# A change to a kernel

A Trainium2 kernel in raw Bass. Each change is traced through the code before it is run; then its result is given, and at the end why.

## The kernel

This version passes the check below. Parts that the changes do not touch are left out, as marked.

~~~python
import concourse.bass as bass
from concourse import mybir
from contextlib import ExitStack
P = 128
SG = 8
def network(nc, a, out, N, E):
    fp32, i32, bf16 = mybir.dt.float32, mybir.dt.int32, mybir.dt.bfloat16
    ALU, ACT = mybir.AluOpType, mybir.ActivationFunctionType
    AX = mybir.AxisListType.X
    PE_ = mybir.EngineType.PE
    SP_ = mybir.EngineType.SP
    DVE_, ACT_ = mybir.EngineType.DVE, mybir.EngineType.Activation
    D = a["x"].shape[1]
    ED = a["edge_attr_32"].shape[1]
    R0 = a["L0_gnn_weight"].shape[0]
    R3 = a["L3_gnn_W_r"].shape[0]
    NR = a["L3_gnn_rule_ids"].shape[0]
    TE = -(-E // P)
    TN = -(-N // P)
    SLOTS = -(-(TE + TN - 1) // (2 * SG)) * 2 * SG
    G = SLOTS // SG
    SC = -(-SLOTS // P)
    NT = TN + 1
    assert NT % 2 == 0 and SLOTS - (TE + TN - 1) <= 1 and G % 2 == 0
    M = NT // 2
    C = NT * D
# ... lines 27 to 30 left out
    with ctx:
# ... lines 32 to 41 left out
        table1_d = dram("table1", (NT * P, D))
        table2_d = dram("table2", (NT * P, D))
        table3_d = dram("table3", (NT * P, R3 * 2 * D))
# ... lines 45 to 47 left out
        W = D + 1
        PIECES = (16, 16, 12, 8)
        FIRST = [sum(PIECES[:c]) for c in range(len(PIECES))]
        START = [SG * f for f in FIRST]
        ROWS_OF = [SG * n for n in PIECES]
        flat = sb("flat", [P, SLOTS * D])
        values = flat[:, 0:2 * P * W].rearrange("p (s d) -> p s d", d=W)
        taken = [0]
        def early(rows_, shape, dt=fp32):
# ... lines 57 to 59 left out
            x = flat[0:rows_, taken[0]:taken[0] + n]
            taken[0] += n
            assert taken[0] <= SLOTS * (D - 3)
            if dt != fp32:
                x = x.bitcast(dt)
            if len(shape) == 1:
                return x
# ... lines 67 to 72 stand in the diff
        iota_slot = sb("iota_slot", [P, SC])
        iota_tile = sb("iota_tile", [P, SC])
        iota_p = sb("iota_p", [P, 1])
        iota_node = sb("iota_node", [P, NT])
        zeros = sb("zeros", [P, 512])
        fill_i = early(1, [2 * P], i32)
        zero_i = early(1, [P], i32)
# ... lines 80 to 90 left out
        wr3 = sb("wr3", [P, R3, D])
# ... lines 92 to 96 left out
        rule_ids = sb("rule_ids", [NR, 1], i32)
        rule_rows = sb("rule_rows", [NR, D])
# ... lines 99 to 101 left out
        rel_key = sb("rel_key", [P, R3, D])
        def row(name, t0=0, t1=NT):
# ... lines 104 to 117 left out
        tile_idx1 = early(P, [TE], i32)
        tile_idx3 = sb("tile_idx3", [P, TE], i32)
# ... lines 120 to 124 left out
        uvT = sb("uvT", [P, 3 * C])
# ... lines 126 to 139 left out
        TG = -(-TE // SG)
        TRING = PLACES // SG
# ... lines 142 to 145 left out
        oh = sb("oh", [P, 2, SG, P])
# ... lines 147 to 152 left out
        msg = sb("msg", [P, 2, SG, D])
# ... lines 154 to 163 left out
        ps = ctx.enter_context(nc.psum_tensor("ps", [P, 4096], fp32))
        acc = ps[:, 0:2048]
# ... lines 166 to 179 left out
        assert TN % CH == 0 and src_oh_at + BINS * BIN <= taken[0] and (2 * PICK + PICK) * P <= M * P
        src_oh = flat[:, src_oh_at:src_oh_at + BINS * BIN].bitcast(bf16).rearrange("p (q t k) -> p q t k", q=BINS, t=CH)
# ... lines 182 to 187 left out
        drop = sb("drop", [1, 1])
        drop_b = sb("drop_b", [P, 1])
        rescale = sb("rescale", [P, NT])
# ... lines 191 to 197 stand in the diff
        wqk = early(P, [2 * NR])
        bqk = early(P, [NR])
# ... lines 200 to 205 left out
        assert 8 < M <= 16 and M * P + 2 * NR * M <= 2048
        def pair(name):
            return paired[:, PAIRS.index(name), :]
# ... lines 209 to 211 left out
        assert all((SHIFT + PITCH * n) // 512 == (SHIFT + PITCH * n + W - 1) // 512 for n in range(NT)) and SHIFT + PITCH * NT <= 2048
        mixed = acc[:, SHIFT:SHIFT + PITCH * NT].rearrange("p (t d) -> p t d", d=PITCH)
        QR = D + NR
# ... lines 215 to 217 left out
        KEPT = (PIECES[LAST - 1] * SG) * W
        assert KEPT + WIDE - W + ROWS_OF[LAST] * WIDE <= 2 * P * W
        padded = flat[:, KEPT + WIDE - W:KEPT + WIDE - W + ROWS_OF[LAST] * WIDE]
# ... lines 221 to 232 left out
        def s(name):
            if name not in S:
                S[name] = sem(name)
            return S[name]
        for name in ("init", "const", "scratch", "x_in", "weights", "dst_in", "dve"):
            s(name)
        tile_gat = [s(f"tiles_gathered{b}") for b in range(TRING)]
# ... lines 240 to 244 left out
        assert G % RING == 0
# ... lines 246 to 252 left out
        def slot_places(engine, g):
            return loaded(engine, slot_row[0:1, g, 1, :], (PLACES - 1) * W)
        def slot_places3(engine, g):
            return loaded(engine, slot_row[0:1, g, 2, :], (PLACES - 1) * 2 * D)
        def tiles_in(k):
            return min(SG, TE - k * SG)
# ... lines 259 to 270 stand in the diff
            for g in range(G):
                step(g, g % RING, G - g)
        BIG, FAR = 1e38, 2.0 ** 20
        def chunk(eng, c, step):
            for lg in range(PIECES[c]):
                step(FIRST[c] + lg, lg, lg % RING, PIECES[c] - lg)
        def summed(c, lg, left):
# ... lines 278 to 281 left out
            if c == 2:
                once = PIECES[c] - RING
                return [FIRST[c - 1] + lg] if lg < once else [FIRST[c - 1] + once + 2 * (lg - once) + k for k in range(2)]
            return [FIRST[c - 1] + 2 * lg + k for k in range(2)] if 2 * lg < PIECES[c - 1] else []
        def half_of(c, lg, b, left, k):
            return b % 2 if c < 2 or (c == 2 and left > RING) else k
        assert PIECES == (16, 16, 12, 8) and sum(PIECES) == G and SC == 4 and RING == 4
# ... lines 289 to 293 left out
        for q in range(2):
            hf = slice(q * D, (q + 1) * D)
# ... lines 296 to 318 left out
        def _(sp):
# ... lines 320 to 327 left out
            for j, name in enumerate(("src", "edge_type_16", "edge_type_8")):
                sp.dma_start(tile_pack[:, j, 0:SC - 1, :], a[name][0:(SC - 1) * P * P].rearrange("(c p k) -> p c k", p=P, k=P)).then_inc(s("tiles_in"), 16)
                sp.dma_start(tile_pack[0:TE - 1 - (SC - 1) * P, j, SC - 1, :],
                             a[name][(SC - 1) * P * P:full].rearrange("(p k) -> p k", k=P)).then_inc(s("tiles_in"), 16)
                sp.dma_start(tile_pack[TE - 1 - (SC - 1) * P:TE - (SC - 1) * P, j, SC - 1, 0:ELAST], a[name][full:E].unsqueeze(0)).then_inc(s("tiles_in"), 16)
            dflat = dst_d.rearrange("t k -> (t k)")
            sp.dma_start(dflat[1:E + 1].rearrange("(p k) -> p k", k=E // 16), a["dst"].rearrange("(p k) -> p k", k=E // 16)).then_inc(s("scratch"), 16)
            for j, name in enumerate(("src", "dst", "edge_type_16", "edge_type_8")):
                sp.dma_start(pack_d[0:TE - 1, j * P:(j + 1) * P], a[name][0:full].rearrange("(t k) -> t k", k=P)).then_inc(s("scratch"), 16)
                sp.dma_start(pack_d[TE - 1:TE, j * P:j * P + ELAST], a[name][full:E].unsqueeze(0)).then_inc(s("scratch"), 16)
# ... lines 338 to 341 left out
            def table_out(l, n, b, table):
                sp.wait_ge(s("tabA"), NT * l + n + 1)
                sp.wait_ge(s("tabB"), NT * l + n + 1)
                sp.dma_start(table[bass.ds(n * P, P), :], stage[:, b, :]).then_inc(tab[b], 16)
# ... lines 346 to 353 left out
            sp.dma_start(ea_d[E:TE * P, :].rearrange("n d -> (n d)").unsqueeze(0), zeros[0:1, :].unsqueeze(1).broadcast_to([1, (TE * P - E) * ED // 512, 512])).then_inc(s("ea_scratch"), 16)
# ... lines 355 to 364 left out
            def plain_table(src_, table, signal, count):
                for k, (t0, t1) in enumerate(HALVES):
                    sp.wait_ge(s(signal), count + k)
                    sp.dma_start(table[t0 * P:t1 * P, :].rearrange("(t p) d -> p t d", p=P), part(src_, t0, t1)).then_inc(s("plain_table_out"), 16)
            def src_in(q, b):
                first = (q + 1) * 2 * SG + 2 * SG - PICK
                sp.dma_start(src_row[:, b], src_d[first:first + PICK, :].rearrange("t k -> (t k)").unsqueeze(0).broadcast_to([P, PICK * P])).then_inc(srcs[b], 16)
# ... lines 372 to 374 left out
            plain_table(h[:], table1_d, "h", 3)
# ... lines 376 to 378 left out
            plain_table(u, table2_d, "plain_table", 1)
# ... lines 380 to 382 left out
            def drow_in(k, g, b):
                sp.wait_ge(s("ohT"), k * G + g + 1)
                sp.dma_start(drow[:, b], drel_d[bass.ds(g * SG, SG), :].rearrange("t k -> (t k)").unsqueeze(0).broadcast_to([P, SG * P])
                             .rearrange("p (s k) -> p s k", s=SG)).then_inc(drows[b], 16)
            sp.wait_ge(s("ea_slot_out"), 16 * SC)
# ... lines 388 to 393 stand in the diff
            sp.wait_ge(s("x_done"), 1)
            sp.dma_start(out[0:HALVES[0][1] * P, :].rearrange("(t p) d -> p t d", p=P), part(xs, *HALVES[0])).then_inc(s("stored"), 16)
            sp.wait_ge(s("x_done"), 2)
# ... lines 397 to 400 left out
        def _(pool):
            nc.gpsimd.iota(iota_n[:], pattern=[[1, P]], base=0, channel_multiplier=0, allow_small_or_imprecise_dtypes=True).then_inc(s("const"), 1)
# ... lines 403 to 407 left out
            nc.gpsimd.memset(ident[:], 0.0).then_inc(s("ident0"), 1)
            pool.wait_ge(s("ident0"), 1)
            nc.gpsimd.affine_select(out=ident[:], in_=ident[:], compare_op=ALU.not_equal, fill=1.0, base=0,
# ... lines 411 to 413 left out
            pool.dma_start(dflat[0:1].unsqueeze(0), fill_i[0:1, 0:1]).then_inc(s("scratch_fill"), 16)
            pool.dma_start(dflat[E + 1:(TE + 1) * P].unsqueeze(0), fill_i[0:1, 0:(TE + 1) * P - E - 1]).then_inc(s("scratch_fill"), 16)
# ... lines 416 to 419 left out
            for c in range(SC):
                n = min(P, SLOTS - START[c])
                at_ = bass.IndirectOffsetOnAxis(ap=slot_ti[0:n, c:c + 1], axis=0)
# ... lines 423 to 433 stand in the diff
                if g >= TRING:
                    pool.wait_ge(s("used"), g - TRING + 3 + 3)
                gather_tiles(0, g, table0_d.rearrange("n (r d) -> (n r) d", d=D), lambda p: got0[:, p, 0:D], tile_idx0)
                if g in TAKE_EA:
# ... lines 438 to 441 left out
                    nc.gpsimd.indirect_dma_start(ea_rows[0:ROWS_OF[c], :], None, ea_d.rearrange("(t e) d -> t (e d)", e=P),
                                                 bass.IndirectOffsetOnAxis(ap=slot_ti[0:ROWS_OF[c], c:c + 1], axis=0)).then_inc(s("ea_taken"), 16)
            pool.wait_ge(s("weights"), NW)
            nc.gpsimd.indirect_dma_start(rule_rows[:], None, a["L3_gnn_rule_emb"][:, :],
                                         bass.IndirectOffsetOnAxis(ap=rule_ids[:, 0:1], axis=0)).then_inc(s("rule_rows"), 16)
            pool.wait_ge(s("plain_table_out"), 32)
            for g in range(TG):
                if g >= TRING:
                    pool.wait_ge(s("used"), G + g - TRING + 3 + 3)
                gather_tiles(1, g, table1_d[:, :], lambda p: got0[:, p, 0:D], tile_idx1)
            pool.wait_ge(s("plain_table_out"), 64)
            for g in range(TG):
# ... lines 454 to 466 stand in the diff
                gather_tiles(3, k, table3_d.rearrange("n (r d) -> (n r) d", d=2 * D), lambda p: got3[:, p, :], tile_idx3)
        @block.vector
        def _(dve):
            V = nc.vector
            chain = [0]
            def link(ins):
                chain[0] += 1
                ins.then_inc(s("dve"), 1)
                dve.wait_ge(s("dve"), chain[0])
# ... lines 476 to 482 left out
            def stage_free(eng, l, n):
                before = l * len(range(n % 4, NT, 4)) + n // 4
                if before:
                    eng.wait_ge(tab[n % 4], 16 * before)
            def table_half(n):
                dve.wait_ge(s("tab_ps"), 2 * n + 1)
                stage_free(dve, 0, n)
                V.tensor_copy(stage[:, n % 4, 0:512], acc[:, (n % 2) * 1024:(n % 2) * 1024 + 512]).then_inc(s("tabA"), 1)
            sums, squares = [0], [0]
            def centred(x, t0, t1):
                link(V.tensor_reduce(mean[:, t0:t1], part(x, t0, t1), AX, ALU.add))
                link(V.tensor_scalar(mean[:, t0:t1], mean[:, t0:t1], 1.0 / D, None, ALU.mult))
                V.tensor_tensor(part(v, t0, t1), part(x, t0, t1), mean[:, t0:t1].unsqueeze(2).broadcast_to([P, t1 - t0, D]), ALU.subtract).then_inc(s("centred"), 1)
            def deviation(between=None):
# ... lines 497 to 500 left out
                V.tensor_scalar(var[:], var[:], 1.0 / D, EPS, ALU.mult, ALU.add).then_inc(s("var"), 1)
# ... lines 502 to 508 left out
            def rectified():
                deviation()
                for t0, t1 in HALVES:
                    V.scalar_tensor_tensor(part(h, t0, t1), part(v, t0, t1), 0.0, each(std, t0, t1), ALU.max, ALU.mult).then_inc(s("h"), 1)
# ... lines 513 to 531 left out
            V.tensor_scalar(slot_n128[:], slot_n[:], float(P), None, ALU.mult).then_inc(s("slot_t"), 1)
# ... lines 533 to 537 left out
            dve.wait_ge(s("tiles_in"), 16 * 9)
# ... lines 539 to 568 left out
            def segment_bounds():
# ... lines 570 to 585 left out
                V.tensor_reduce(low_T[:], aux[0:2 * SC, 1024:1024 + P], AX, ALU.min).then_inc(s("bounds"), 1)
# ... lines 587 to 599 left out
            def onehots(g, b):
                for j in range(SG):
                    last = V.tensor_scalar(oh[:, b, j, :], iota_n[:], drel[:, bass.ds(g * SG + j, 1)], None, ALU.is_equal)
                last.then_inc(s("oh"), 1)
            def onehots_T(k, g, b):
                dve.wait_ge(drows[b], (k * G // 2 + 1) * 16 + (g - b) * 8)
                V.tensor_scalar(ohT[:, b], drow[:, b], iota_p[:, 0:1], None, ALU.is_equal).then_inc(s("ohT"), 1)
# ... lines 607 to 621 left out
            def picked(q, b):
                dve.wait_ge(s("src_used"), BINS + TN // CH * (q + 1))
                first = ((q + 1) * 2 * SG + 2 * SG - PICK) % PLACES
                V.tensor_reduce(got0[:, first:first + PICK, 0:D], picked_ps[b].rearrange("p k a d -> p k d a"), AX, ALU.add).then_inc(s("picked"), 1)
# ... lines 626 to 645 left out
            def blocks(name, ps_):
                for q in range(2):
                    hf = slice(q * D, (q + 1) * D)
# ... lines 649 to 654 left out
            V.tensor_reduce(rel_sum[:], wr3[:], AX, ALU.add).then_inc(s("rel_sum"), 1)
# ... lines 656 to 671 left out
            for q in range(2):
                hf = slice(q * D, (q + 1) * D)
# ... lines 674 to 681 left out
            for q in range(2):
                hf = slice(q * D, (q + 1) * D)
# ... lines 684 to 704 left out
            for t0, t1 in HALVES:
                V.tensor_tensor(part(u, t0, t1), part(tiles(acc), t0, t1), each(rcnt, t0, t1), ALU.mult).then_inc(s("u"), 1)
# ... lines 707 to 717 left out
            for k, (t0, t1) in enumerate(HALVES):
                dve.wait_ge(s("node_mm"), 5 + k)
                V.tensor_copy(part(u, t0, t1), part(tiles(acc), t0, t1)).then_inc(s("plain_table"), 1)
# ... lines 721 to 723 left out
            for k, (t0, t1) in enumerate(HALVES):
                dve.wait_ge(s("node_mm"), 9 + k)
                V.tensor_tensor(part(pre2, t0, t1), part(pre2, t0, t1), part(tiles(acc), t0, t1), ALU.add).then_inc(s("update_in"), 1)
# ... lines 727 to 735 left out
            def step2(g, b, left):
# ... lines 737 to 739 left out
                if g < TG:
                    tiles_landed(dve, 2, g)
                place = slot_places(DVE_, g)
                for j in range(SG):
                    last = V.tensor_tensor(msg[:, b % 2, j, :], eb[b % 2][:, j * D:(j + 1) * D], got[:, bass.ds(place[j], D)], ALU.add)
# ... lines 745 to 750 left out
            V.tensor_copy(part(u, t0, t1), part(tiles(acc), t0, t1)).then_inc(s("u"), 1)
            for k, (t0, t1) in enumerate(HALVES):
                dve.wait_ge(s("node_mm"), 13 + k)
                V.tensor_tensor(part(v, t0, t1), part(tiles(acc), t0, t1), part(pre2, t0, t1), ALU.add).then_inc(s("silu_in"), 1)
            for k, (t0, t1) in enumerate(HALVES):
                dve.wait_ge(s("node_mm"), 15 + k)
                V.tensor_tensor(part(v, t0, t1), part(tiles(acc), t0, t1), part(h, t0, t1), ALU.add).then_inc(s("centred"), 1)
            deviation(lambda: link(V.tensor_tensor(v, v, row("L2_gnn_gamma"), ALU.mult)))
            for t0, t1 in HALVES:
                link(V.tensor_tensor(part(v, t0, t1), part(v, t0, t1), each(std, t0, t1), ALU.mult))
# ... lines 761 to 766 stand in the diff
                V.tensor_tensor(stage[:, n % 4, :].rearrange("p (r q d) -> p r q d", q=2, d=D)[:, :, 1, :],
                                aux[:, n * D:(n + 1) * D].unsqueeze(1).broadcast_to([P, R3, D]), rel_key[:], ALU.add).then_inc(s("tabA"), 1)
            for k, (t0, t1) in enumerate(HALVES):
                dve.wait_ge(s("node_mm"), 19 + k)
# ... lines 771 to 783 stand in the diff
                V.tensor_copy(rule_e[:, lg * SG:(lg + 1) * SG, :].rearrange(both_halves, q=2), qr_ps[g % 2][:, :, :, D:QR])
                for j in range(SG):
                    last = V.tensor_tensor(msg[:, 0, j, :], qr_ps[g % 2][:, j // 4, j % 4, 0:D], flat[:, bass.ds(place[j] + (RING3 + D), D)], ALU.mult)
                last.then_inc(s("prod"), 1)
                dve.wait_ge(s("prod"), g + 3)
                V.tensor_reduce(base[:, g * SG:(g + 1) * SG], msg[:, 0], AX, ALU.add).then_inc(s("scored"), 1)
            def weights_of(w, b):
                dve.wait_ge(s("used"), 3 * G + w + 1)
                for j in range(SG):
                    last = V.tensor_scalar(oh[:, b % 2, j, :], iota_n[:], drel[:, bass.ds(w * SG + j, 1)], base[:, bass.ds(w * SG + j, 1)], ALU.is_equal, ALU.mult)
                last.then_inc(s("oh"), 1)
            def last_weights_of(k):
                w = FIRST[LAST] + k
                dve.wait_ge(s("used"), 3 * G + (w + 1 if k < 2 else FIRST[LAST] + 2 if k < 4 else w - 1))
                for j in range(SG):
                    last = V.tensor_scalar((oh, ohT)[k % 4 // 2][:, k % 2, j, :], iota_n[:], drel[:, bass.ds(w * SG + j, 1)], base[:, bass.ds(w * SG + j, 1)], ALU.is_equal, ALU.mult)
                last.then_inc(s("oh"), 1)
            def step3(c):
                def step(g, lg, b, left):
                    if left > 1:
                        before3(g + 1, (b + 1) % 2)
# ... lines 805 to 810 stand in the diff
                dve.wait_ge(s("sm_ps"), 4 * c + 1)
                link(V.tensor_tensor(top[0:n], room[0][0:n, 0:P], valid[0:n, c, :], ALU.min))
                link(V.tensor_tensor_scan(fore[0:n], seg_start[0:n, c, :], top[0:n], -BIG, ALU.add, ALU.max))
# ... lines 814 to 831 left out
                V.tensor_tensor(prob[:, 0:n, :], rule_e[:, 0:n, :], scores.unsqueeze(2).broadcast_to([P, n, NR]), ALU.add)
                link(V.tensor_tensor(prob_m[:, 0:n, :], rule_e[:, 0:n, :], room[0][:, 0:n].unsqueeze(2).broadcast_to([P, n, NR]), ALU.add))
# ... lines 834 to 836 left out
                link(V.tensor_reduce(scores, prob[:, 0:n, :], AX, ALU.add))
                if c == LAST:
                    last_weights_of(0)
                if c:
                    dve.wait_ge(s("drop_ps"), c)
                    link(V.tensor_copy(drop_b[:], room[1][:, 0:1]))
                    link(V.scalar_tensor_tensor(rescale[:], held[:, 0, c - 1, :], drop_b[:, 0:1], held[:, 1, c - 1, :], ALU.mult, ALU.add))
                    dve.wait_ge(s("used"), 2 + 3 * G + FIRST[c])
                    link(V.tensor_tensor(mixed[:, :, 0:W], mixed[:, :, 0:W], rescale[:].unsqueeze(2).broadcast_to([P, NT, W]), ALU.mult))
                else:
                    link(V.memset(values[:, :, D:W], 1.0))
                dve.sem_inc(s("mixed"), 1)
            dve.sem_inc(s("scored"), 2)
# ... lines 850 to 855 stand in the diff
                last_weights_of(k)
            dve.wait_ge(s("used"), 2 + 4 * G)
            link(V.tensor_scalar(den[:], mixed[:, :, D], 1e-30, None, ALU.max))
            link(V.reciprocal(den[:], den[:]))
            for t0, t1 in HALVES:
                link(V.tensor_tensor(part(v, t0, t1), mixed[:, t0:t1, 0:D], each(den, t0, t1), ALU.mult))
                V.tensor_tensor(part(v, t0, t1), part(v, t0, t1), row("L3_gnn_bias", t0, t1), ALU.add).then_inc(s("centred"), 1)
            deviation(lambda: link(V.tensor_tensor(v, v, row("L3_gnn_ln_g"), ALU.mult)))
            for t0, t1 in HALVES:
                link(V.tensor_tensor(part(v, t0, t1), part(v, t0, t1), each(std, t0, t1), ALU.mult))
# ... lines 866 to 868 left out
        def _(act):
            A = nc.scalar
            roots, moved, squares = [0], [0], [0]
            def root():
                for t0, t1 in HALVES:
                    squares[0] += 1
                    act.wait_ge(s("centred"), squares[0])
                    A.activation(part(u, t0, t1), part(v, t0, t1), ACT.Square).then_inc(s("squared"), 1)
                roots[0] += 1
                act.wait_ge(s("var"), roots[0])
                A.activation(std[:], var[:], ACT.Sqrt).then_inc(s("std"), 1)
            def take_transposed(dest):
                for m in range(0, M, 4):
                    n = min(4, M - m)
                    act.wait_ge(s("T_ps"), moved[0] + 1)
                    A.copy(dest[:, m:m + n, :], tp[moved[0] % 2][:, 0:n * P].rearrange("p (m k) -> p m k", m=n)).then_inc(s("T_sb"), 1)
# ... lines 885 to 891 left out
            for n in range(NT):
# ... lines 893 to 896 left out
                if n >= EARLY:
                    act.wait_ge(s("tab_ps"), 2 * n + 1)
                    A.copy(stage[:, n % 4, 0:512], acc[:, at_:at_ + 512]).then_inc(s("tabA"), 1)
                act.wait_ge(s("tab_ps"), 2 * n + 2)
                A.copy(stage[:, n % 4, 512:1024], acc[:, at_ + 512:at_ + 1024]).then_inc(s("tabB"), 1)
# ... lines 902 to 921 left out
            for k, (t0, t1) in enumerate(HALVES):
                act.wait_ge(s("elu_in"), 1 + k)
                A.activation(part(v, t0, t1), part(v, t0, t1), ACT.Exp).then_inc(s("elu_exp"), 1)
            root()
            take_transposed(hT)
            def take_ea(g, b):
                act.wait_ge(s("eaT_ps"), g + 3)
                act.wait_ge(s("eb_ps"), g + 1)
                A.copy(eaT[:, b % 2], tp[b % 2][:, 0:2 * P].rearrange("p (q k) -> p q k", q=2)).then_inc(s("eaT_sb"), 1)
            def step2(g, b, left):
# ... lines 932 to 934 left out
                A.activation(msg[:, b % 2], msg[:, b % 2], ACT.Silu).then_inc(s("silu"), 1)
# ... lines 936 to 940 left out
            A.copy(part(u, t0, t1), part(tiles(acc), t0, t1)).then_inc(s("u_second"), 1)
            take_transposed(uT)
            for k, (t0, t1) in enumerate(HALVES):
                act.wait_ge(s("silu_in"), 1 + k)
                A.activation(part(u, t0, t1), part(v, t0, t1), ACT.Silu).then_inc(s("silu_out"), 1)
# ... lines 946 to 948 left out
            take_transposed(hT)
            for n in range(NT):
                act.wait_ge(s("tab_ps"), 2 * NT + n + 1)
# ... lines 952 to 962 stand in the diff
                        to = padded_rows[:, lg * SG:(lg + 1) * SG, 0:D]
                    else:
                        to = values[:, START[c] % (2 * P) + lg * SG:START[c] % (2 * P) + (lg + 1) * SG, 0:D]
# ... lines 966 to 971 stand in the diff
                if c == LAST:
                    act.wait_ge(s("used"), 2 + 3 * G + FIRST[LAST - 1])
                    A.copy(flat[:, KEPT:KEPT + WIDE - W], zeros[:, 0:WIDE - W])
# ... lines 975 to 980 stand in the diff
                    A.activation(drop[:], drop[:], ACT.Exp, scale=float(D) ** -0.5).then_inc(s("drop"), 1)
                A.activation(prob[:, 0:n, :], prob[:, 0:n, :], ACT.Exp, scale=float(D) ** -0.5).then_inc(s("exp_out"), 1)
            root()
        @block.tensor
        def _(pe):
# ... lines 986 to 995 left out
            for c in range(SC):
                last = T.matmul(aux[:, 1024 + c * P:1024 + (c + 1) * P], reach[:, c:c + 1].broadcast_to([P, P]), ident[:], start=True, stop=True)
            last.then_inc(s("reach_row"), 1)
            def node_transposes(src, *ready):
                for m in range(0, M, 4):
# ... lines 1001 to 1004 left out
                    for j in range(m, min(M, m + 4)):
                        last = T.transpose(tp[moved[0] % 2][:, (j - m) * P:(j - m + 1) * P], part(src, 2 * j, 2 * j + 2).rearrange("p t d -> p (t d)"), ident[:])
# ... lines 1007 to 1018 left out
            def table_ps(l, n):
                hf = slice((n % 2) * D, (n % 2) * D + D)
                lhs = hT[hf, n // 2, :]
                if l == 0:
                    at_ = (n % 2) * 1024
                    for r, freed in enumerate(("tabA", "tabB")):
                        if n >= 2:
                            pe.wait_ge(s(freed), n - 1)
                        T.matmul(acc[:, at_ + 512 * r:at_ + 512 * r + 512], lhs, w0[hf].rearrange("p r d -> p (r d)")[:, 512 * r:512 * r + 512], start=True, stop=True).then_inc(s("tab_ps"), 1)
                else:
                    if n >= 4:
                        pe.wait_ge(s("tabB"), NT + n - 3)
                    T.matmul(acc[:, (n % 4) * 512:(n % 4) * 512 + 512], lhs, wr3[hf].rearrange("p r d -> p (r d)"), start=True, stop=True).then_inc(s("tab_ps"), 1)
            def clear_sums():
                for c in range(4):
                    T.matmul(acc[:, 512 * c:512 * c + 512], zeros[:, 0:P], zeros[:], start=True, stop=True, skip_group_check=True)
# ... lines 1035 to 1050 left out
            def gathered_sums(l):
                pitch, shift, width = ((PITCH, SHIFT, W), (D, 0, D))[l]
                def step(g, b, left):
# ... lines 1054 to 1056 left out
                    place = slot_places(PE_, g)
                    pe.wait_ge(s("oh"), l * G + g + 1)
# ... lines 1059 to 1103 left out
            T.transpose(aux[0:2 * SC, 1024:1024 + P], lows[:], ident[:]).then_inc(s("bounds_ps"), 1)
            pe.wait_ge(s("bounds"), 2)
            T.matmul(aux[:, 1536:1536 + 2 * SC], low_T[:].broadcast_to([2 * SC, P]), ident[0:2 * SC, 0:2 * SC], start=True, stop=True).then_inc(s("bounds_ps"), 1)
# ... lines 1107 to 1124 left out
            T.matmul(aux[:, 1664:1664 + NR], wk3[:].rearrange("p q d -> p (q d)"), ruleT[:], start=True, stop=True).then_inc(s("prep_ps"), 1)
            pe.wait_ge(s("prep"), 2)
            T.matmul(aux[:, 1024:1024 + NR], wqT, key_rule[:], start=True, stop=True)
            T.matmul(aux[:, 1024 + NR:1024 + 2 * NR], bq_col.broadcast_to([D, P]), key_rule[0:D, :], start=True, stop=True).then_inc(s("prep_ps"), 1)
# ... lines 1129 to 1137 left out
            pe.wait_ge(s("plain_table"), 2)
# ... lines 1139 to 1158 left out
            def step2(g, b, left):
# ... lines 1160 to 1168 left out
                pe.wait_ge(s("oh"), 2 * G + g + 1)
                pe.wait_ge(s("silu"), g + 1)
                sum_into_nodes(b % 2, n, msg[:, b % 2])
# ... lines 1172 to 1176 left out
            node_products(acc, uT, pair("w23"))
            node_transposes(u, *both("silu_out", 1))
            node_products(acc, uT, pair("w4"))
            node_transposes(h[:], *both("h", 7))
            pe.wait_ge(s("T_sb"), moved[0])
            node_products(aux, hT, pair("wk1"))
            for n in range(NT):
                table_ps(1, n)
            pe.wait_ge(s("tabA"), 2 * NT)
# ... lines 1186 to 1191 stand in the diff
                for j in range(SG):
                    last = T.matmul(qr_ps[g % 2][:, j // 4, j % 4], ohT[:, b % 2, j, :], qn_room[:, bass.ds(n[j] * QR, P)], start=True, stop=True)
                last.then_inc(s("qr_ps"), 1)
            def weigh(w, lw, b, n=None):
                n = n or slot_tiles(PE_, w)
                pe.wait_ge(s("oh"), 3 * G + w + 1)
                pe.wait_ge(s("values"), w + 1)
                for j in range(SG):
                    last = T.matmul(acc[:, bass.ds(n[j] * PITCH + SHIFT, W)], oh[:, b % 2, j, :], values[:, bass.ds(lw * SG + j, 1), :].rearrange("p s d -> p (s d)"),
                                    start=False, stop=True, skip_group_check=True)
                last.then_inc(s("used"), 1)
            def step3(c):
                def step(g, lg, b, left):
# ... lines 1205 to 1210 stand in the diff
            def mix(c):
                n = ROWS_OF[c]
                pe.wait_ge(s("scored"), 2 + FIRST[c] + PIECES[c])
                T.transpose(room[0][0:n, 0:P], base[:, START[c]:START[c] + n], ident[:]).then_inc(s("sm_ps"), 1)
                pe.wait_ge(s("sm"), 3 * c + 1)
                T.transpose(room[1][0:1, 0:n], fore[0:n, P - 1:P], ident[0:n, 0:n])
                T.transpose(room[2][0:1, 0:n], back[0:n, 0:1], ident[0:n, 0:n]).then_inc(s("sm_ps"), 1)
                pe.wait_ge(s("sm"), 3 * c + 2)
                T.matmul(room[3][0:n, 0:1], carry_f[0:1, 0:n], ident[0:1, 0:1], start=True, stop=True)
                T.matmul(room[3][0:n, 1:2], carry_b[0:1, 1:n + 1], ident[0:1, 0:1], start=True, stop=True).then_inc(s("sm_ps"), 1)
                pe.wait_ge(s("sm"), 3 * c + 3)
                T.transpose(room[0][:, 0:n], top[0:n, :], ident[0:n, 0:n]).then_inc(s("sm_ps"), 1)
                if c:
# ... lines 1224 to 1232 stand in the diff
                w = FIRST[LAST] + k
                from_left = loaded(PE_, slot_aside[0:1, 0, k, :], ASIDE)
                at_ = loaded(PE_, slot_aside[0:1, 1, k, :], room_of(NT - 1))
                pe.wait_ge(s("oh"), 3 * G + w + 1)
                pe.wait_ge(s("values"), w + 1)
                for j in range(SG):
                    last = T.matmul(acc[:, bass.ds(at_[j], WIDE)], (oh, ohT)[k % 4 // 2][:, k % 2, j, :],
                                    flat[:, bass.ds(from_left[j] + (KEPT + WIDE - W - ASIDE + (k * SG + j) * WIDE), WIDE)],
                                    start=False, stop=True, skip_group_check=True)
# ... lines 1242 to 1257 left out
~~~

## The check

Each version is built for the chip and then run in the instruction-level simulator with its race detector on. The run must end, and the outputs must be finite and agree with the reference within bounds. A version can fail by a data race, a semaphore race, a deadlock, NaN or inf, wrong values, a read of memory that it has not written, or a refusal by the build. The simulator fills memory that was never written with NaN and refuses most reads of bytes that still belong to an earlier tile. The race detector takes semaphore waits and drains, with what follows from them, as order. Queue order serves between TensorE's matmuls and transposes, except in the row-tile case below; on another engine it does not order a compute instruction's write after an earlier compute instruction's read, whatever the distance. It also counts as data races, when nothing orders them, two engines on one PSUM bank and 32-partition quadrant, reads included; two matmuls from different row tiles of one tiling mode into one bank and quadrant; and two Pool instructions in which different Q7 cores both read or both write the same 16 partitions, the cores being counted from each operand's start partition. A wait on an engine's compute instruction covers its earlier compute instructions. Most reads of SBUF or PSUM bytes last written under another tensor's name are refused, padding included.

## Change 1, to the kernel above

~~~diff
--- before.py
+++ after.py
@@ -67,6 +67,7 @@
             names = "abcd"[:len(shape)]
             return x.rearrange(f"p ({' '.join(names)}) -> p {' '.join(names)}", **dict(zip(names, shape)))
         PLACES = 64
+        WHOLE = (0, 16)
         got = early(P, [PLACES * W])
         ident = sb("ident", [P, P])
         iota_n = sb("iota_n", [P, P])
@@ -191,7 +192,24 @@
         den = sb("den", [P, NT])
         prob = uvT[:, 0:P * NR].rearrange("p (s r) -> p s r", r=NR)
         prob_m = uvT[:, P * NR:2 * P * NR].rearrange("p (s r) -> p s r", r=NR)
+        assert WHOLE[1] <= PIECES[0] and 2 * WHOLE[1] <= 2 * P // R3 and 2 * P * NR + 2 * WHOLE[1] * D <= 2 * C
+        ahead3 = uvT[:, 2 * P * NR:2 * P * NR + 2 * WHOLE[1] * D].rearrange("p (t d) -> p t d", d=D)
+        oh_room = oh.rearrange("p b j k -> p (b j k)")
+        typeT = oh_room[:, 0:2 * P].rearrange("p (c k) -> p c k", c=2)
+        sides3 = oh_room[:, 256:256 + 2 * R3 * D].rearrange("p (q r d) -> p q r d", q=2, d=D)
+        type3_room = oh_room[:, 1280:1280 + 2 * P]
+        type3 = type3_room[:, 0:2 * WHOLE[1] * R3].rearrange("p (t r) -> p t r", r=R3)
+        aheadT3 = oh_room[:, 1536:1536 + 2 * P].rearrange("p (b k) -> p b k", b=2)
+        type3_i = oh_room[:, 1792:1792 + 2 * WHOLE[1]].bitcast(i32).rearrange("p (k q) -> p k q", q=2)
+        sel = oh_room[:, 1824:1832]
+        of_eight = oh_room[:, 1840:1856]
+        rel_one = oh_room[:, 1856:1856 + D]
+        h_room = h.rearrange("p t d -> p (t d)")
+        rel_rows = h_room[:, 0:16 * D].rearrange("p (c d) -> p c d", d=D)
+        wk1_both = h_room[:, 16 * D:16 * D + P]
+        assert R3 * 16 == P
         RING3 = 2 * P * W
+        got3 = flat[:, RING3:RING3 + PLACES * 2 * D].rearrange("p (t d) -> p t d", d=2 * D)
         assert RING3 + PLACES * 2 * D <= SLOTS * (D - 3) and 2 * P * NR <= C
         PAIRS = ("wk1", "w1a", "w1b", "w3a", "wq", "wl", "wr", "w23", "w4", "centre")
         paired = early(P, [len(PAIRS), P])
@@ -259,12 +277,14 @@
         PICKS = 22
         def picks_of(k):
             return PICK if k % 2 and 1 <= k // 2 <= PICKS else 0
+        def ahead_of(l, k):
+            return 2 if l in (0, 3) and k < WHOLE[l // 3] else 0
+        def fetched(l, k):
+            return tiles_in(k) - ahead_of(l, k) - (picks_of(k) if l == 1 else 0)
         def tiles_landed(eng, l, k):
             b = k % TRING
-            def gathered_in(n, q):
-                return tiles_in(q) - (picks_of(q) if n == 1 else 0)
-            of_layers = sum(gathered_in(n, q) for n in range(l) for q in range(b, TG, TRING))
-            eng.wait_ge(tile_gat[b], 16 * (of_layers + sum(gathered_in(l, q) for q in range(b, k + 1, TRING))))
+            of_layers = sum(fetched(n, q) for n in range(l) for q in range(b, TG, TRING))
+            eng.wait_ge(tile_gat[b], 16 * (of_layers + sum(fetched(l, q) for q in range(b, k + 1, TRING))))
         EARLY = 6
         TAKE_EA = (12, 22, 32, 42)
         def groups(eng, step):
@@ -388,6 +408,7 @@
             for g in range(G):
                 drow_in(0, g, g % 2)
                 ea_in(g, g % 2)
+            plain_table(h[:], table1_d, "h", 7)
             tables_out(1, table3_d)
             for g in range(G):
                 drow_in(1, g, g % 2)
@@ -423,11 +444,16 @@
                 nc.gpsimd.indirect_dma_start(pack[0:n, c, :, :].rearrange("p a k -> p (a k)"), None, pack_d[:, :], at_).then_inc(s("packed"), 16)
                 nc.gpsimd.indirect_dma_start(dprev[0:n, c, :], None, dst_d[:, :], at_).then_inc(s("packed"), 16)
                 nc.gpsimd.indirect_dma_start(dnext[0:n, c, :], None, dst_d[:, :], at_, element_offset=2).then_inc(s("packed"), 16)
+            def gather_ahead(l, rows_):
+                for i in range(2 * WHOLE[l // 3]):
+                    t = i // 2 * SG + SG - 2 + i % 2
+                    nc.gpsimd.indirect_dma_start(rows_[:, i, :], None, table1_d[:, :],
+                                                 bass.IndirectOffsetOnAxis(ap=tile_idx1[:, t:t + 1], axis=0)).then_inc(s("ahead_in"), 16)
             pool.wait_ge(s("tables_made"), 1)
             for b in range(4):
                 pool.wait_ge(tab[b], 16 * len(range(b, NT, 4)))
             def gather_tiles(l, k, table, dest, idx):
-                for t in range(k * SG, k * SG + tiles_in(k) - (picks_of(k) if l == 1 else 0)):
+                for t in range(k * SG, k * SG + fetched(l, k)):
                     at_ = bass.IndirectOffsetOnAxis(ap=idx[:, t:t + 1], axis=0)
                     nc.gpsimd.indirect_dma_start(dest(t % PLACES), None, table, at_).then_inc(tile_gat[k % TRING], 16)
             for g in range(TG):
@@ -454,13 +480,15 @@
                 if g >= TRING:
                     pool.wait_ge(s("edge_sum"), g - TRING + 3 + 2)
                 gather_tiles(2, g, table2_d[:, :], lambda p: got0[:, p, 0:D], tile_idx1)
+            pool.wait_ge(s("plain_table_out"), 96)
+            gather_ahead(3, ahead3)
             for b in range(4):
                 pool.wait_ge(tab[b], 32 * len(range(b, NT, 4)))
-            got3 = flat[:, RING3:RING3 + PLACES * 2 * D].rearrange("p (t d) -> p t d", d=2 * D)
             for k in range(TG):
                 if k == 3:
                     pool.wait_ge(s("node_mm"), 20)
                     pool.wait_ge(s("qn"), 4)
+                    pool.wait_ge(s("key_parts"), 1)
                 if k >= TRING:
                     pool.wait_ge(s("scored"), k - TRING + 3 + 3)
                     pool.wait_ge(s("values"), k - TRING + 3 + 1)
@@ -761,6 +789,15 @@
                 link(V.tensor_tensor(part(xs, t0, t1), part(xs, t0, t1), part(v, t0, t1), ALU.add))
                 centred(xs, t0, t1)
             rectified()
+            link(V.tensor_reduce(sel, ident.rearrange("p (i r) -> p r i", r=R3), AX, ALU.add))
+            link(V.tensor_reduce(of_eight, ident.rearrange("p (c r) -> p c r", r=R3), AX, ALU.add))
+            link(V.tensor_tensor(sides3[:, 0], rel_key[:], sel.unsqueeze(2).broadcast_to([P, R3, D]), ALU.mult))
+            link(V.tensor_reduce(rel_one, sides3[:, 0].rearrange("p r d -> p d r"), AX, ALU.add))
+            if 2 * WHOLE[1] * R3 < 2 * P:
+                link(V.memset(type3_room[:, 2 * WHOLE[1] * R3:], 0.0))
+            link(V.tensor_scalar(type3_i, tile_idx3[:, 0:SG * WHOLE[1]].rearrange("p (k j) -> p k j", j=SG)[:, :, SG - 2:SG], R3 - 1, None, ALU.bitwise_and))
+            V.tensor_tensor(type3, type3_i.rearrange("p k q -> p (k q)").unsqueeze(2).broadcast_to([P, 2 * WHOLE[1], R3]),
+                            iota_n[:, 0:R3].unsqueeze(1).broadcast_to([P, 2 * WHOLE[1], R3]), ALU.is_equal).then_inc(s("types"), 1)
             for n in range(NT):
                 dve.wait_ge(s("node_mm"), 17 + (n >= HALVES[1][0]))
                 stage_free(dve, 1, n)
@@ -771,13 +808,30 @@
                 V.tensor_tensor(qn[:, t0:t1, 0:D], part(tiles(aux), t0, t1), row("L3_gnn_Wq_bias", t0, t1), ALU.add).then_inc(s("qn"), 1)
             V.tensor_tensor(qn[:, :, D:QR], aux[:, M * P:M * P + NT * NR].rearrange("p (t r) -> p t r", r=NR),
                             bqk.unsqueeze(1).broadcast_to([P, NT, NR]), ALU.add).then_inc(s("qn"), 1)
+            dve.wait_ge(s("plain_table_out"), 96)
+            V.tensor_copy(wk1_both, pair("wk1")).then_inc(s("key_parts"), 1)
+            V.tensor_tensor(rel_rows, rel_one.unsqueeze(1).broadcast_to([P, 16, D]), of_eight.unsqueeze(2).broadcast_to([P, 16, D]), ALU.mult).then_inc(s("key_parts"), 1)
             def before3(g, b):
                 dve.wait_ge(s("qr_ps"), g + 1)
                 onehots_T(1, g, b)
+            def of_type3(k):
+                place = (k * SG + SG - 2) % PLACES
+                dve.wait_ge(s("ahead_done"), 0 + k)
+                dve.wait_ge(s("ahead_mm"), 0 + k + 1)
+                for q in range(2):
+                    V.tensor_tensor(sides3[:, q], acc[:, 512 * q:512 * q + 512].rearrange("p (r d) -> p r d", d=D),
+                                    type3[:, 2 * k + q].unsqueeze(2).broadcast_to([P, R3, D]), ALU.mult).then_inc(s("ahead_read"), 1)
+                dve.wait_ge(s("ahead_read"), 0 + 2 * k + 2)
+                if k >= TRING:
+                    dve.wait_ge(s("scored"), k - TRING + 3 + 3)
+                    dve.wait_ge(s("values"), k - TRING + 3 + 1)
+                V.tensor_reduce(got3[:, place:place + 2, 0:D], sides3.rearrange("p q r d -> p q d r"), AX, ALU.add).then_inc(s("ahead_done"), 1)
             def score(g, lg, b):
                 place = slot_places3(DVE_, g)
                 if g < TG:
                     tiles_landed(dve, 3, g)
+                if g < WHOLE[1]:
+                    dve.wait_ge(s("ahead_keys"), g + 1)
                 dve.wait_ge(s("scored"), g + 2)
                 dve.wait_ge(s("qr_ps"), g + 3)
                 both_halves = "p (q s) d -> p q s d"
@@ -805,6 +859,8 @@
                     for k, w in enumerate(summed(c, lg, left)):
                         weights_of(w, half_of(c, lg, b, left, k))
                     score(g, lg, b)
+                    if g + 1 < WHOLE[1]:
+                        of_type3(g + 1)
                 return step
             def mix(c):
                 n = ROWS_OF[c]
@@ -850,6 +906,8 @@
             dve.sem_inc(s("prod"), 2)
             for c in range(SC):
                 before3(FIRST[c], 0)
+                if c == 0:
+                    of_type3(0)
                 chunk(dve, c, step3(c))
                 mix(c)
             for k in range(1, PIECES[LAST]):
@@ -952,11 +1010,24 @@
                 stage_free(1, n)
                 A.copy(stage[:, n % 4, :].rearrange("p (r q d) -> p r q d", q=2, d=D)[:, :, 0, :],
                        acc[:, (n % 4) * 512:(n % 4) * 512 + 512].rearrange("p (r d) -> p r d", d=D)).then_inc(s("tabB"), 1)
+            def turned3(k):
+                act.wait_ge(s("ahead_T"), 0 + k + 1)
+                if k >= 2:
+                    act.wait_ge(s("ahead_mm"), 0 + k - 1)
+                A.copy(aheadT3[:, k % 2], acc[:, 1536:1536 + P]).then_inc(s("ahead_sb"), 1)
+            def keys3(k):
+                place = (k * SG + SG - 2) % PLACES
+                act.wait_ge(s("ahead_mm"), 0 + k + 1)
+                if k >= TRING:
+                    act.wait_ge(s("scored"), k - TRING + 3 + 3)
+                A.copy(got3[:, place:place + 2, D:2 * D], acc[:, 1024:1024 + 2 * D].rearrange("p (q d) -> p q d", q=2)).then_inc(s("ahead_keys"), 1)
             def step3(c):
                 def step(g, lg, b, left):
                     place = slot_places3(ACT_, g)
                     if g < TG:
                         tiles_landed(act, 3, g)
+                    if g < WHOLE[1]:
+                        act.wait_ge(s("ahead_done"), 0 + g + 1)
                     if c == 2:
                         act.wait_ge(s("used"), 3 * G + g - 2 * PIECES[0] + 3)
                     if c == LAST:
@@ -966,6 +1037,10 @@
                     for j in range(SG):
                         last = A.copy(to[:, j, :], flat[:, bass.ds(place[j] + RING3, D)])
                     last.then_inc(s("values"), 1)
+                    if g + 1 < WHOLE[1]:
+                        keys3(g + 1)
+                    if g + 2 < WHOLE[1]:
+                        turned3(g + 2)
                 return step
             for c in range(SC):
                 n = ROWS_OF[c]
@@ -975,6 +1050,12 @@
                     for lg in range(PIECES[LAST]):
                         A.copy(padded_rows[:, lg * SG:(lg + 1) * SG, W:WIDE], zeros[:, 0:SG * (WIDE - W)].rearrange("p (s d) -> p s d", s=SG))
                     A.activation(padded_rows[:, :, D:W], zeros[:, 0:ROWS_OF[LAST]].unsqueeze(2), ACT.Copy, bias=1.0).then_inc(s("padding"), 1)
+                if c == 0:
+                    act.wait_ge(s("typeT_ps"), 1)
+                    A.copy(typeT, acc[:, 1536:1536 + 2 * P].rearrange("p (c k) -> p c k", c=2)).then_inc(s("typeT_sb"), 1)
+                    turned3(0)
+                    keys3(0)
+                    turned3(1)
                 chunk(act, c, step3(c))
                 act.wait_ge(s("exp_in"), c + 1)
                 if c:
@@ -1186,6 +1267,24 @@
             node_products(aux, hT, pair("wq"), more=wqk)
             pe.wait_ge(s("tabB"), 2 * NT)
             pe.wait_ge(s("qn"), 4)
+            pe.wait_ge(s("types"), 1)
+            for c in range(2):
+                last = T.transpose(acc[:, 1536 + c * P:1536 + (c + 1) * P], type3_room[:, c * P:(c + 1) * P], ident[:])
+            last.then_inc(s("typeT_ps"), 1)
+            def turned3(k):
+                T.transpose(acc[:, 1536:1536 + P], ahead3[:, 2 * k:2 * k + 2, :].rearrange("p t d -> p (t d)"), ident[:]).then_inc(s("ahead_T"), 1)
+            def typed3(k):
+                pe.wait_ge(s("ahead_sb"), 0 + k + 1)
+                if k:
+                    pe.wait_ge(s("ahead_read"), 0 + 2 * k)
+                    pe.wait_ge(s("ahead_keys"), k)
+                for q in range(2):
+                    hf = slice(q * D, (q + 1) * D)
+                    T.matmul(acc[:, 512 * q:512 * q + 512], aheadT3[hf, k % 2, :], wr3[hf].rearrange("p r d -> p (r d)"), start=True, stop=True)
+                T.matmul(acc[:, 1024:1024 + P], aheadT3[:, k % 2, :], wk1_both, start=True, stop=False, skip_group_check=True)
+                last = T.matmul(acc[:, 1024:1024 + P], typeT[:, k // 8, :], rel_rows[:, 2 * (k % 8):2 * (k % 8) + 2, :].rearrange("p q d -> p (q d)"),
+                                start=False, stop=True, skip_group_check=True)
+                last.then_inc(s("ahead_mm"), 1)
             def query(g, b, n):
                 pe.wait_ge(s("ohT"), G + g + 3)
                 pe.wait_ge(s("prod"), g + 1)
@@ -1205,6 +1304,10 @@
                     n = slot_tiles(PE_, g)
                     earlier = [(w, slot_tiles(PE_, w)) for w in summed(c, lg, left)]
                     query(g, b, n)
+                    if g + 1 < WHOLE[1]:
+                        typed3(g + 1)
+                    if g + 2 < WHOLE[1]:
+                        turned3(g + 2)
                     for k, (w, n_w) in enumerate(earlier):
                         weigh(w, w if c < 3 else w - 2 * PIECES[0], half_of(c, lg, b, left, k), n_w)
                 return step
@@ -1224,9 +1327,18 @@
                     pe.wait_ge(s("drop"), c)
                     T.matmul(room[1][:, 0:1], drop[:].broadcast_to([1, P]), ident[0:1, 0:1], start=True, stop=True).then_inc(s("drop_ps"), 1)
                 pe.wait_ge(s("mixed"), c + 1)
-            clear_sums()
+            pe.wait_ge(s("typeT_sb"), 1)
+            pe.wait_ge(s("key_parts"), 2)
+            pe.wait_ge(s("ahead_in"), 16 * 32)
+            turned3(0)
+            typed3(0)
+            turned3(1)
             for c in range(SC):
                 chunk(pe, c, step3(c))
+                if c == 0:
+                    pe.wait_ge(s("ahead_read"), 32)
+                    pe.wait_ge(s("ahead_keys"), WHOLE[1])
+                    clear_sums()
                 mix(c)
             pe.wait_ge(s("padding"), 1)
             for k in range(PIECES[LAST]):
~~~

### Trace

1. Hunks in order.
- `WHOLE = (0, 16)`.
- New views: `ahead3` in `uvT`; `typeT`, `sides3`, `type3`, `aheadT3`, `type3_i`, `sel`, `of_eight`, `rel_one` in `oh`; `rel_rows`, `wk1_both` in `h`; `got3` hoisted.
- `ahead_of`, `fetched`: layer 3 groups 0..15 gather two tiles fewer; `tile_gat` counts.
- SP: `h` to `table1_d`, `plain_table_out` up to 96.
- Pool: `gather_ahead`, `ahead_in`; a wait on `key_parts` at k == 3.
- DVE: set-up, `types`, `key_parts`, `of_type3` (PSUM banks 0, 1; `ahead_read`, `ahead_done`).
- ACT: `turned3` (bank 3), `keys3` (bank 2), `typeT` copy.
- PE: type transposes, `turned3`, `typed3`; `clear_sums` moved after chunk 0.

2. Shapes. `R3 * 16 == P` gives R3 = 8; `wr3` rows of 512 give D = 64. G = 52, SLOTS = 416, TRING = 8. `8 < M` gives C ≥ 18·64 = 1152. With `QR` rows and `2 * P * NR <= C`, NR is small; the new assert needs 256·NR + 2048 ≤ 2C. With `acc` at 2048 wide and pitch above 65, NT ≤ 30, C ≤ 1920, 2C ≤ 3840, so NR ≤ 7 is needed; NR is not printed. `oh_room` has 2048 columns: 0..256, 256..1280, 1280..1536, 1536..1792, 1792..1824, 1824..1832, 1840..1856, 1856..1920. The views are disjoint and inside. `h_room` needs 1152 columns, within C. All views keep their tensor's name.

3. Gather counts. `gather_tiles` and `tiles_landed` both use `fetched`; for l = 0, `k < 0` never holds. For l = 3, k = 0: tiles 0..5 gathered, places 6, 7 written by `of_type3(0)` and `keys3(0)`. `gather_ahead` makes 32 DMAs, tiles 6, 7, 14, 15, ..., 126, 127, and PE waits `16 * 32`. `plain_table_out`: 32 + 32 + 32 = 96, awaited in full by Pool and DVE. The counts agree.

4. Is `table1_d` overwritten under layer 1's gathers? The write waits on `h` ≥ 7, made by DVE after it has passed `tiles_landed` for layer 2, whose count includes layer 1, so those gathers have landed. Is `ahead3` written under a live `u` or `v`? The gather follows `plain_table_out` 96, which follows `h` 7, which follows DVE's wait on `node_mm` 15, 16 (the `w4` products from `uT`, `u`). Offsets from 256·NR stay clear of `prob`, `prob_m`. The last `root()` on ACT writes `u` in `deviation` before `h` is signalled. Ordered as far as printed.

5. `h` overwritten by `wk1_both`, `rel_rows`. SP's read ends at `plain_table_out` 96, which DVE awaits on the line above. PE's `node_transposes(h[:])` precede `node_mm` 19, 20, awaited by DVE. `pair("wk1")` lives in `flat`; the Pool wait `key_parts` 1 at k == 3 keeps the gathers into `got3` off it. `of_type3(2)` writes places 22, 23, below 24; `of_type3(3)` follows the copy on DVE after its waits on `ahead_read`. ACT's `keys3` follows `ahead_mm`, which follows `key_parts` 2. Closed.

6. Set-up in `oh`. The writes of `sides3[:, 0]`, `type3_i` are linked; `type3` is signalled by `types`. `bitwise_and` has i32 in and out and an integer immediate. `weights_of` writes `oh`; `summed` for c = 0 is left out (lines 278 to 281); chunk 0 has no earlier chunk to weigh. In chunk 1 DVE has passed `mix(0)`'s `sm_ps` wait, behind all PE reads of `typeT`, `aheadT3`. That closes the reuse.

7. Bank 3, PE against ACT. Type transposes into `acc[:, 1536:1792]` follow `pe.wait_ge(tabB, 2 * NT)`. `turned3(0)` follows `typeT_sb`. `turned3(1)` follows `typed3(0)`, which waited `ahead_sb` 1, the copy of turn 0. In step g: `typed3(g+1)` waits `ahead_sb` g + 2, the copy of turn g + 1, then `turned3(g+2)`. Bank 3 is free each time. ACT's `turned3(k)` overwrites `aheadT3[:, k % 2]` after `ahead_mm` k − 1, that is `typed3(k-2)`. Correct.

8. Banks 0, 1, 2. `typed3(k)` waits `ahead_read` 2k and `ahead_keys` k: for k = 1, values 2 and 1; for k = 15, 30 and 15. DVE reads banks 0, 1, ACT reads banks 2, 3, so no bank is shared. `typed3(0)` follows `tabB` 2·NT. Row tiles: q = 0 (partitions 0..63) writes bank 0, q = 1 bank 1, different banks. The full-array pair in bank 2 has `start=True` first; the Trainium skill, page "PSUM — Partial Sum Buffer", states that the second matmul then adds where the first set the bits. `clear_sums` waits `ahead_read` 32 and `ahead_keys` 16; bank 3's last copy is `ahead_sb` 16, awaited by `typed3(15)`. `weigh` starts in chunk 1, after the clear.

9. `sides3` on DVE. `of_type3(k)` waits `ahead_done` k, the reduce of k − 1, before rewriting; the reduce waits `ahead_read` 2k + 2. For k = 0 the earlier reader `rel_one` reduce is linked. Both hazards are closed.

10. `got3` ring. For k = 8 the place is 70 % 64 = 6, reusing group 0's. DVE waits `scored` 6 and `values` 4, the Pool's own constants. `scored` starts at 2, so 6 is `score(3)`; DVE has issued up to `score(7)`, ACT's `values` 4 is step 3. ACT's `keys3(8)` waits `scored` 6 for the key half that only DVE reads. For k = 15: `scored` 13 = `score(10)`, issued. Readers: ACT waits `ahead_done` g + 1, DVE `ahead_keys` g + 1. Can slot group g read a tile of group above g? Slots are at least as advanced as tiles, the rule behind `tiles_landed(…, g)`. Does DVE's `score(g)` read the value half it wrote? It reads `RING3 + D` onward only. The register-held `bass.ds` read could be taken as spanning more, but the simulator runs with actual offsets.

11. First use of places 6, 7, 14, 15, 22, 23 in `flat`. Earlier users of the region below place 24 were already overwritten by Pool without extra waits beyond `tab`; DVE and ACT write them later, behind `qn` and `ahead_mm`. `paired` readers on PE are done by `node_mm` 20. No conflict appears.

12. Deadlock. DVE: `before3(0)`, `of_type3(0)` needs `ahead_mm` 1; PE needs `types`, `typeT_sb`, `key_parts` 2, `ahead_in`, `ahead_sb` 1, none behind `of_type3(0)`. The priming increments of `qr_ps` and `ohT` are left out. Pool: `gather_ahead` precedes the `tab` waits. SP: `plain_table` precedes `tables_out(1)` and needs only `h` 7, 8. Step 0: PE `query(0)`, `typed3(1)` needs `ahead_read` 2, `ahead_keys` 1, `ahead_sb` 2, all from the prologue. ACT step 0: `keys3(1)` needs `ahead_mm` 2, `turned3(2)` needs `ahead_T` 3, both in PE's step 0. PE step 1: `typed3(2)` needs `of_type3(1)`, after `score(0)`, which needs `query(0)`. The chain advances.

13. Values. `tile_idx3 & 7` is the type if the index is src·8 + type; `type3` is one-hot. Value: `aheadT3` half q times `wr3[hf]`, selected by type. Key: `wk1_both` as block pair, plus `typeT[p = t·8 + r]` times `rel_rows[p, c] = rel_key[p % 8] · [p // 8 == c]`, c = 2(k % 8) + q, chunk k // 8. For k = 9, q = 1: tile 19, chunk 1, c = 3. Matches. `table1_d` holds the new `h`, indexed by `tile_idx1`, an `early` buffer; whether its bytes survive to layer 3 rests on offsets left out, though layer 2 still uses it and `values` is written later.

14. Weighing. No fault follows from the printed lines. The riskiest new accesses are the PSUM reuse of bank 3, closed by `pe.wait_ge(s("ahead_sb"), 0 + k + 1)`, and the overwrite of `h`, closed by `dve.wait_ge(s("plain_table_out"), 96)`. Residual risks are the `uvT` overlap and the size assert. The version is forecast to pass.

Verdict before the run: it passes the check (chance of passing: 66 in 100).

### Result

The version passed the check.

## Why change 1 passed

A near version failed with a data race:

~~~text
PsumBankConflict: PSUM bank conflict (core 0): PE WRITE(ps) and the earlier PE WRITE(ps) both use PSUM bank 2, partitions 0-31, and nothing orders them: the earlier instruction is PE instruction #4465 and engine PE is only synchronized with PE instructions through #4461. PSUM collision: two Tensor Engine matmuls from different row tiles (stationary operands at SBUF partitions 0 and 64, tiling mode 64x128) write the same PSUM bank quadrant (partitions 0-127 and 0-127) without ordering. The PE array runs different row tiles of one tiling mode concurrently; on trn2 this is NRT error 1004 (PSUM_COLLISION) at 4 or more fp32 columns per matmul and silently wrong sums at 1-2 columns.
[cut]
~~~

From that version to this one (the hunks that bear on the fault; 3 others are left out):

~~~diff
--- before.py
+++ after.py
@@ -203,10 +203,10 @@
         type3_i = oh_room[:, 1792:1792 + 2 * WHOLE[1]].bitcast(i32).rearrange("p (k q) -> p k q", q=2)
         sel = oh_room[:, 1824:1832]
-        of_block = oh_room[:, 1832:1840]
         of_eight = oh_room[:, 1840:1856]
         rel_one = oh_room[:, 1856:1856 + D]
-        wk1_both = oh_room[:, 1920:1920 + D]
-        rel_rows = msg[:, 1]
-        assert R3 == SG and 2 * R3 * P == 2048
+        h_room = h.rearrange("p t d -> p (t d)")
+        rel_rows = h_room[:, 0:16 * D].rearrange("p (c d) -> p c d", d=D)
+        wk1_both = h_room[:, 16 * D:16 * D + P]
+        assert R3 * 16 == P
         RING3 = 2 * P * W
         got3 = flat[:, RING3:RING3 + PLACES * 2 * D].rearrange("p (t d) -> p t d", d=2 * D)
@@ -813,4 +809,7 @@
             V.tensor_tensor(qn[:, :, D:QR], aux[:, M * P:M * P + NT * NR].rearrange("p (t r) -> p t r", r=NR),
                             bqk.unsqueeze(1).broadcast_to([P, NT, NR]), ALU.add).then_inc(s("qn"), 1)
+            dve.wait_ge(s("plain_table_out"), 96)
+            V.tensor_copy(wk1_both, pair("wk1")).then_inc(s("key_parts"), 1)
+            V.tensor_tensor(rel_rows, rel_one.unsqueeze(1).broadcast_to([P, 16, D]), of_eight.unsqueeze(2).broadcast_to([P, 16, D]), ALU.mult).then_inc(s("key_parts"), 1)
             def before3(g, b):
                 dve.wait_ge(s("qr_ps"), g + 1)
@@ -1283,10 +1282,7 @@
                     hf = slice(q * D, (q + 1) * D)
                     T.matmul(acc[:, 512 * q:512 * q + 512], aheadT3[hf, k % 2, :], wr3[hf].rearrange("p r d -> p (r d)"), start=True, stop=True)
-                for q in range(2):
-                    hf = slice(q * D, (q + 1) * D)
-                    c, v_ = (2 * k + q) // 16, (2 * k + q) % 16
-                    rel = slice(v_ // 8 * D, (v_ // 8 + 1) * D)
-                    T.matmul(acc[:, 1024 + q * D:1024 + (q + 1) * D], aheadT3[hf, k % 2, :], wk1_both[hf], start=True, stop=False, skip_group_check=True)
-                    last = T.matmul(acc[:, 1024 + q * D:1024 + (q + 1) * D], typeT[rel, c, :], rel_rows[rel, v_ % 8, :], start=False, stop=True, skip_group_check=True)
+                T.matmul(acc[:, 1024:1024 + P], aheadT3[:, k % 2, :], wk1_both, start=True, stop=False, skip_group_check=True)
+                last = T.matmul(acc[:, 1024:1024 + P], typeT[:, k // 8, :], rel_rows[:, 2 * (k % 8):2 * (k % 8) + 2, :].rearrange("p q d -> p (q d)"),
+                                start=False, stop=True, skip_group_check=True)
                 last.then_inc(s("ahead_mm"), 1)
             def query(g, b, n):
~~~

The easiest place to break is the key product in PE's `typed3`, which goes to `acc[:, 1024:1024 + P]`. Column 1024 is the start of bank 2 (1024 / 512).

The near version looped over `q` and wrote `acc[:, 1024 + q * D:1024 + (q + 1) * D]` from `aheadT3[hf, k % 2, :]` and `typeT[rel, c, :]`. Those stationary operands hold 64 partitions and start at partition 0 or 64. Both outputs lie in bank 2 on all 128 partitions, with no wait between them. The message names this case: row tiles at partitions 0 and 64, tiling mode 64x128, bank 2. Which two of those matmuls are #4465 and its partner is not printed.

The rule comes from the message and from the Trainium skill, page "PSUM — Partial Sum Buffer": different row tiles may not use one bank at once, and disjoint columns do not help. The two sources agree.

The passing version uses `aheadT3[:, k % 2, :]` with the 128-wide `wk1_both`, and `typeT[:, k // 8, :]` with a 16-block `rel_rows`. Both span all partitions, so queue order serves. The value matmuls keep their `hf` row tiles, but `acc[:, 512 * q:512 * q + 512]` sends them to banks 0 and 1. A run on the chip: not run.

The trace in hindsight. Step 8 decided it: row tiles in banks 0 and 1, a full-array pair in bank 2. Step 14 ranked bank 3 and `h` as riskiest instead.

Step 4 is false in "The last `root()` on ACT writes `u` in `deviation` before `h` is signalled": the last `root()` follows the chunk loop; the one meant serves `rectified()`. Step 10 is loose, not wrong, in "It reads `RING3 + D` onward only": `score` reads D columns from `place[j] + (RING3 + D)`, the key half of each place.

Steps 6, 11, 12 and 13 rested on left-out lines, step 2 on the unprinted NR. The pass settles the size assert, the `uvT` overlap and the survival of `tile_idx1`, in the simulator.

To carry over. When a change adds matmuls whose stationary operand is a partition slice such as `[hf]`, work out the PSUM bank of each output. Slices starting at different partitions, in one tiling mode, need different banks or quadrants, or a wait or an explicit drain between them, while full 128-partition operands are covered by queue order.
